# A change to a kernel

A Trainium2 kernel in raw Bass. Each change is traced through the code before it is run; then its result is given, and at the end why.

## The inputs

From the reference program:

~~~python
kernel_name = 'mk_decoder_preln_d1_seqx_r8_6795c0'
~~~

The reference program's inputs, by name, type and shape:

~~~text
x: float32 [128, 64, 128]
ctx_1024: float32 [128, 64, 128]
mask_BxS2_if1: int32 [128, 64]
L0_attn_Wq: float32 [128, 128]
L0_attn_Wk: float32 [128, 128]
L0_attn_Wv: float32 [128, 128]
L0_attn_Wo: float32 [128, 128]
L0_ffn_ln_scale: float32 [128]
L0_ffn_ln_bias: float32 [128]
L0_ffn_gate_w: float32 [8, 128]
L0_ffn_Wg: float32 [8, 128, 256]
L0_ffn_Wu: float32 [8, 128, 256]
L0_ffn_Wd: float32 [8, 256, 128]
L0_ffn_sWg: float32 [128, 256]
L0_ffn_sWu: float32 [128, 256]
L0_ffn_sWd: float32 [256, 128]
~~~

## The kernel

This version passes the check below. Parts that the changes do not touch are left out, as marked.

~~~python
import numpy as np
import concourse.bass as bass
from concourse import mybir
from contextlib import ExitStack
F32 = mybir.dt.float32
BF16 = mybir.dt.bfloat16
F32R = mybir.dt.float32r
I32 = mybir.dt.int32
ALU = mybir.AluOpType
ACT = mybir.ActivationFunctionType
AX = mybir.AxisListType.X
P = 128
SEQS, T, D = 128, 64, 128
# ... lines 14 to 31 left out
E, INTER, TOP = 8, 256, 2
CH = INTER // P
# ... lines 34 to 38 left out
UNROLL = 15
# ... lines 40 to 48 left out
EARLY_SUM, SUM_EVERY = PART_FIRST[1] + UNROLL - 1, 3
ROWS = sum(PART_ROWS)
ROW = D + 2
NOWHERE = 1 << 20
LAG = 6
E_RING = 6
TILE_BITS = 7
C_STEPS = 21
X_FIRST = 4 * GT
B_LOADS = 4
SET_ZERO, SET_DVE = 9, 8
Y_RING = 4
SB_ALIGN = 32
CONST = {"ident": P, "late": T, "cos": HALF, "turn": C * HALF, "row": RH, "half": C, "order": E, "before": P,
         "region": len(PARTS) * E, "place": GT * TOP, "upto": E * E, "tile": TILE_MAX, "tile_row": TILE_MAX}
CONST_AT = dict(zip(CONST, np.cumsum([0, *CONST.values()])[:-1].tolist()))
CONST_N = sum(CONST.values())
def shape_constants():
    c = np.zeros((P, CONST_N), np.float32)
    def part(name):
        return c[:, CONST_AT[name]:CONST_AT[name] + CONST[name]]
    p = np.arange(P)
    part("ident")[:] = np.eye(P)
    part("late")[:] = np.where((p % T)[:, None] < np.arange(T)[None, :], NEVER, 0.0)
    inv = np.float32(10000.0) ** (-np.arange(HALF, dtype=np.float32) / np.float32(HALF))
    ang = (p % T).astype(np.float32)[:, None] * inv[None, :].astype(np.float32)
    part("cos")[:] = np.cos(ang)
    part("turn")[:] = np.concatenate([-np.sin(ang), np.sin(ang)], axis=1)
    part("row")[:] = (p // DH % RH)[:, None] == np.arange(RH)[None, :]
    part("half")[:] = (p // T)[:, None] == np.arange(C)[None, :]
    part("order")[:] = np.arange(E, 0, -1)[None, :]
    part("before")[:] = p[:, None] < p[None, :]
    part("region")[:] = np.concatenate([at + np.arange(E) * r for at, r in zip(PART_AT, REGIONS)])[None, :]
    n = np.arange(GT * TOP)
    part("place")[:] = p[:, None] + (n // TOP * P + n % TOP * TOKENS)[None, :]
    part("upto")[:] = np.tril(np.ones((E, E))).reshape(1, -1)
    part("tile")[:] = np.concatenate([np.arange(m) for m in PART_TILES])[None, :]
    part("tile_row")[:] = np.concatenate([at // P + np.arange(m) for at, m in zip(PART_AT, PART_TILES)])[None, :]
    return c
def on(g):
    return not isinstance(g, int) or 0 <= g < GROUPS
def since(g, first):
    return not isinstance(g, int) or g >= first
def decoder_block(nc, x, ctx, mask, wq, wk, wv, wo, ln_scale, ln_bias, gate_w, wg, wu, wd, swg, swu, swd,
                  consts, out):
    routed = nc.dram_tensor("routed", [ROWS, ROW], F32, kind="Internal").ap()
    mixed = nc.dram_tensor("mixed", [TOP * TOKENS, D], F32, kind="Internal").ap()
    with ExitStack() as stack:
        def sb(name, shape, dt=F32):
            room_of[name] = -(-nc.sbuf_base // SB_ALIGN) * SB_ALIGN
            return stack.enter_context(nc.sbuf_tensor(name, shape, dt))
        def in_room_of(other, name, shape, dt):
            return nc.alloc_sbuf_tensor_at(name, shape, dt, offset=room_of[other])
        room_of = {}
        pair_x = stack.enter_context(nc.psum_tensor("pair_x", [P, PN], F32))
        pair_y = stack.enter_context(nc.psum_tensor("pair_y", [P, PN], F32))
        banks = [pair[:, n * 512:(n + 1) * 512] for pair in (pair_x, pair_y) for n in range(2)]\
# ... lines 106 to 112 stand in the diff
        wqkvT = sb("wqkvT", [P, 3 * D])
        woT = sb("woT", [P, D])
        gateT = sb("gateT", [P, E])
        gate_sum = sb("gate_sum", [P, E])
        lnp = sb("lnp", [P, 2])
        shared_up_w = sb("shared_up_w", [P, 2, INTER])
        shared_down_w = sb("shared_down_w", [P, CH, D])
        before = sb("before", [P, P], BF16)
        ones = sb("ones", [P, P], BF16)
        never = sb("never", [P, C, T], BF16)
        query = sb("query", [P, T], BF16)
        minus_half = sb("minus_half", [P, GT])
        epsilon = sb("epsilon", [P, GT])
        minus_one = sb("minus_one", [P, GT])
        def const(name):
            return con[:, CONST_AT[name]:CONST_AT[name] + CONST[name]]
        ident, late, cos, turn, row, halves, order = (
            const(n) for n in ("ident", "late", "cos", "turn", "row", "half", "order"))
        a_stat = sb("a_stat", [P, GT, 6])
        a_mv = sb("a_mv", [P, GT, 2])
        a_rs = sb("a_rs", [P, GT])
        a_nm = sb("a_nm", [P, GT])
        a_xn = sb("a_xn", [P, GT, D])
        a_xnT = sb("a_xnT", [P, GN])
        qk = sb("qk", [P, GT * 2 * D])
        rot = sb("rot", [P, GT * 2 * D])
        phi = sb("phi", [P, GT * 2 * D])
        qT = sb("qT", [P, 2, GN])
        KQ = sb("KQ", [P, E * 2 * INTER])
        Kt, Qt = (KQ[:, n * 2 * GN:(n + 1) * 2 * GN].rearrange("p (m n) -> p m n", m=2) for n in range(2))
        Vblk = sb("Vblk", [P, 2, GS, R, C, E9])
        Qblk = sb("Qblk", [P, RING, 2, RH, T])
        Am = sb("Am", [P, 2, 2, 2, RH, T])
        a_den = sb("a_den", [P, 2, R * C])
        a_rec = sb("a_rec", [P, 2, R * C])
        a_y = sb("a_y", [P, GT, D])
        a_yT = sb("a_yT", [P, GN])
        b_stat = sb("b_stat", [P, GT, 6])
        b_mv = sb("b_mv", [P, GT, 2])
        b_rs = sb("b_rs", [P, GT])
        b_nm = sb("b_nm", [P, GT])
        b_xn = sb("b_xn", [P, GT, D])
        ctxP = sb("ctxP", [P, GT, D])
        ctxD = sb("ctxD", [P, GS, D])
        maskB = sb("maskB", [P, GN], I32)
        ctxT = sb("ctxT", [P, 2, GN])
        mask_rows = sb("mask_rows", [P, SEQS // T, T], I32)
        bias = sb("bias", [P, SEQS // T, T], BF16)
        Kblk = sb("Kblk", [P, RING, 2, RH, T])
        Cblk = sb("Cblk", [P, 2, GS, 2, C, RH // 2, 2, E9])
        mx = sb("mx", [P, 2, 2 * R])
        Ex = sb("Ex", [P, 2, 2, 2, RH, T])
        ExT = sb("ExT", [P, 2, 2, R // 2, C, T])
        b_rec = sb("b_rec", [P, 2, R * C])
# ... lines 167 to 202 left out
        s_h = Vblk[:, :, :, :, :, :].rearrange("p m b r c e -> p (m b r c e)")[:, 0:2 * CH * GN]\
            .rearrange("p (m c n) -> p m c n", m=2, c=CH)
        WUP_N = E * 2 * INTER
        wup_hi = in_room_of("xfT", "wup_hi", [P, E, 2, INTER], F32R)
        wup_lo = in_room_of("KQ", "wup_lo", [P, E, 2, INTER], F32R)
        f_x = in_room_of("ExT", "f_x", [P, UNROLL, ROW], F32)
        f_xT_hi = in_room_of("phi", "f_xT_hi", [P, 3, P], F32R)
        f_xT_lo = in_room_of("qT", "f_xT_lo", [P, 3, P], F32R)
        s_x_hi = in_room_of("qk", "s_x_hi", [P, 2, GN], F32R)
        s_x_lo = in_room_of("rot", "s_x_lo", [P, 2, GN], F32R)
        shared_up_hi = in_room_of("a_xn", "shared_up_hi", [P, 2, INTER], F32R)
        shared_up_lo = in_room_of("a_xnT", "shared_up_lo", [P, 2, INTER], F32R)
        f_sg, f_h, f_hT = (room[:, n * 3 * INTER:(n + 1) * 3 * INTER].rearrange("p (m i) -> p m i", i=INTER)
                           for room, n in ((qk[:, :], 0), (rot[:, :], 0), (Am[:].rearrange("p m i s r n -> p (m i s r n)"), 0)))
        f_y = in_room_of("Ex", "f_y", [P, UNROLL, D], F32)
        y_in = Cblk[:].rearrange("p m b i c r q e -> p (m b i c r q e)")
        y_in2 = Kblk[:].rearrange("p m s r n -> p (m s r n)")
        names = """w_in x_in0 x_in1 x_in2 con_in s_in m_in ffw_in set_z set_ps set_cp set_ps2 set_d
            a_st a_ag a_pw a_rsd a_xnd a_xnT_ps a_xnTd a_qk_ps a_qkd a_v_ps a_vd a_r2 a_r1 a_mn a_ex a_ph
            a_qT_ps a_kT_ps a_qb a_qb0 a_s a_am a_av a_dn a_rc a_yd a_yT_ps a_yTd a_o a_x1
            b_st b_ag b_pw b_rsd b_xnd b_qT_ps b_qcd b_in b_cT_ps b_cTd b_bi b_kb b_cb b_s b_mx b_sb
            b_e b_eT_ps b_eTd b_av b_rc b_qt b_yd
            c_st c_ag c_pw c_rsd c_xf c_cp c_v1 c_v2 c_ve2 c_rsd2 c_xfT_ps c_xfTd c_lg_ps c_ch c_ex c_seld
            c_ps c_posd c_hitd c_atd c_read c_idxd c_tick c_sc0 c_sc1
            t_ch t_done t_spare t_padded
            s_xh s_xl s_up s_si s_hd s_dn s_ac
            f_xT_ps f_xTd f_xTl w_hi w_lo f_up f_si f_hd f_hT_ps f_hTd f_dn f_yd
            y_ad y_sum y_st""".split()
        S = {n: stack.enter_context(nc.semaphore(n)) for n in names}
        c_sc = [S["c_sc0"], S["c_sc1"]]
        f_in = [stack.enter_context(nc.semaphore(f"f_in{u}")) for u in range(UNROLL)]
        f_out = [stack.enter_context(nc.semaphore(f"f_out{u}")) for u in range(UNROLL)]
        y_ld = [stack.enter_context(nc.semaphore(f"y_ld{u}")) for u in range(Y_RING)]
        block = stack.enter_context(nc.Block())
        tok = x.rearrange("(t s) k d -> (s k) t d", s=2)
        tok_out = out.rearrange("(t s) k d -> (s k) t d", s=2)
        ctx_v = ctx.rearrange("b k d -> k b d")
        ctx_p = ctx.rearrange("(t s) k d -> (s k) t d", s=2)
        mixed_v = mixed.rearrange("(o t p) d -> o p t d", o=TOP, p=P)
        def group(i):
            return bass.ds(i * GT, GT)
        def steps(step):
            for s in range(-3, GROUPS + BEHIND + 1):
                step(s, s % 2)
        def pair_before(g, j):
            return (g, j - 1) if j else (g - 1, NP - 1)
        def s_before(s, n):
            return isinstance(s, int) and s < n
        def s_is_last(s):
            return isinstance(s, int) and s == GROUPS + BEHIND - 1
        def shared_of(s, k):
            return (s - SHARED_FROM) * GS + k - 2 if isinstance(s, int) else -GS
        def routed_slots(slot):
            for n in range(TILE_MAX + LAG):
                slot(*divmod(n, UNROLL))
# ... lines 258 to 265 stand in the diff
        def _(sp):
            sp.dma_start(X[:, 0:GT, :], tok[:, 0:GT, :]).then_inc(S["x_in0"], 16)
            sp.dma_start(con[:, :], consts).then_inc(S["con_in"], 16)
            for n, w in enumerate((wq, wk, wv, wo)):
                sp.dma_start(a_xn[:, n, :], w).then_inc(S["w_in"], 16)
            sp.dma_start(b_xn[0:E, 0, :], gate_w).then_inc(S["w_in"], 16)
            sp.dma_start(lnp[:, 0:1], ln_scale.rearrange("(d a) -> d a", a=1)).then_inc(S["w_in"], 16)
            sp.dma_start(lnp[:, 1:2], ln_bias.rearrange("(d a) -> d a", a=1)).then_inc(S["w_in"], 16)
            sp.dma_start(X[:, GT:X_FIRST, :], tok[:, GT:X_FIRST, :]).then_inc(S["x_in1"], 16)
            def load_ctx(j):
                sp.dma_start(ctxP[:, :, :], ctx_p[:, group(j), :]).then_inc(S["b_in"], 16)
                for half in range(2):
                    sp.dma_start(ctxD[half * T:(half + 1) * T, :, :],
                                 ctx_v[:, bass.ds(j * GS, GS), :]).then_inc(S["b_in"], 16)
                sp.dma_start(maskB[:, :], mask[bass.ds(j * GS, GS), :].rearrange("b k -> (b k)")
                             .rearrange("(o n) -> o n", o=1).to_broadcast([P, GN])).then_inc(S["b_in"], 16)
            for half in range(2):
                sp.dma_start(mask_rows[half * T:(half + 1) * T, :, :], mask.rearrange("(n p) k -> p n k", p=T))\
                    .then_inc(S["m_in"], 16)
            load_ctx(0)
            sp.dma_start(X[:, X_FIRST:TILES, :], tok[:, X_FIRST:TILES, :]).then_inc(S["x_in2"], 16)
            for n, w in enumerate((swg, swu)):
                sp.dma_start(shared_up_w[:, n, :], w).then_inc(S["s_in"], 16)
            sp.dma_start(shared_down_w[:, :, :], swd.rearrange("(c i) d -> i c d", c=CH)).then_inc(S["s_in"], 16)
            sp.wait_ge(S["set_z"], 2)
            sp.wait_ge(S["set_d"], SET_DVE)
            for at, r, spare in zip(PART_AT, REGIONS, PART_SPARE):
                sp.dma_start(routed[at + E * r:at + E * r + spare * P, :].rearrange("(n p) f -> p n f", p=P),
                             pad[:, :].rearrange("p (o f) -> p o f", o=1).to_broadcast([P, spare, ROW]))\
                    .then_inc(S["t_spare"], 16)
            with sp.Fori(1, GROUPS) as j:
                sp.wait_ge(S["con_in"], 16)
                sp.wait_ge(S["b_cT_ps"], j)
                sp.wait_ge(S["b_cb"], 4 * j)
                sp.wait_ge(S["b_cTd"], j)
                load_ctx(j)
            sp.wait_ge(S["a_s"], NP * GROUPS)
            sp.wait_ge(S["b_s"], NP * GROUPS)
            for n, w in enumerate((wg, wu)):
                sp.dma_start(wup[:, :, n, :], w.rearrange("e d i -> d e i")).then_inc(S["ffw_in"], 16)
            for c in range(CH):
                sp.dma_start(wdn[:, :, c, :],
                             wd[:, c * P:(c + 1) * P, :].rearrange("e i d -> i e d")).then_inc(S["ffw_in"], 16)
            def pad_lists(part):
                for e in range(E):
                    first = PART_AT[part] + e * REGIONS[part]
                    n = part * E + e
                    at = sp.value_load(t_pad[0:1, n:n + 1], min_val=first, max_val=first + REGIONS[part] - P)
                    sp.dma_start(routed[bass.ds(at, P), :], pad[:, :]).then_inc(S["t_padded"], 16)
            def load_tile(n):
                t, u = divmod(n, UNROLL)
                at = sp.value_load(t_row[0:1, n:n + 1], min_val=0, max_val=ROWS - P)
                if t:
                    sp.wait_ge(f_out[u], 16 * t)
                sp.dma_start(f_x[:, u, :], routed[bass.ds(at, P), :]).then_inc(f_in[u], 16)
# ... lines 321 to 338 left out
            for n in range(UNROLL):
                load_tile(n)
            pad_lists(1)
            for n in range(UNROLL, TILE_MAX):
# ... lines 343 to 345 left out
                if n == EARLY_SUM:
                    for u in range(UNROLL):
# ... lines 348 to 355 left out
            for u in range(UNROLL):
# ... lines 357 to 361 left out
        def _(pe):
            pe.wait_ge(S["con_in"], 16)
            pe.wait_ge(S["w_in"], 7 * 16)
            for n in range(4):
                pe.transpose(banks[0][:, n * D:(n + 1) * D], a_xn[:, n, :], ident)
            pe.transpose(banks[1][:, 0:E], b_xn[0:E, 0, :], ident[0:E, 0:E]).then_inc(S["set_ps"], 1)
# ... lines 368 to 371 left out
            def a_norm_T(f, d):
# ... lines 373 to 377 left out
                for t in range(GT):
                    ins = pe.transpose(banks[FRONT0][:, t * P:(t + 1) * P], a_xn[:, t, :], ident)
                ins.then_inc(S["a_xnT_ps"], 1)
            def a_project(f, h):
# ... lines 382 to 386 left out
                for m, bank in enumerate((FRONT1, FRONT0)):
                    for t in range(2):
                        n = 2 * m + t
                        ins = pe.matmul(banks[bank][:, t * 2 * D:(t + 1) * 2 * D], a_xnT[:, n * P:(n + 1) * P],
                                        wqkvT[:, 0:2 * D], start=True, stop=True)
                    ins.then_inc(S["a_qk_ps"], 1)
            def a_project_v(f):
                pe.wait_ge(S["a_qkd"], 2 * f + 1)
                for b in range(GS):
                    for c in range(C):
                        ins = pe.matmul(banks[FRONT1][c * T:(c + 1) * T, b * T:(b + 1) * T],
                                        a_xnT[:, b * T:(b + 1) * T],
                                        wqkvT[:, 2 * D:3 * D].rearrange("p (i c x) -> p c i x", i=2, c=C)[:, c],
                                        start=True, stop=True)
                ins.then_inc(S["a_v_ps"], 1)
            def turned_T(bank, a):
                v = rot[:, :].rearrange("p (t a d) -> p t a d", t=GT, a=2)
                w = phi[:, :].rearrange("p (t a d) -> p t a d", t=GT, a=2)
                for t in range(GT):
                    out_t = banks[bank][:, t * P:(t + 1) * P]
                    pe.matmul(out_t, v[:, t, a, :], ident, start=True, stop=False, is_transpose=True)
                    ins = pe.matmul(out_t, w[:, t, a, :], ident, start=False, stop=True, is_transpose=True)
# ... lines 409 to 498 left out
            def a_out_T(h, f, d):
# ... lines 500 to 504 left out
                for t in range(GT):
                    ins = pe.transpose(banks[FRONT0][:, t * P:(t + 1) * P], a_y[:, t, :], ident)
                ins.then_inc(S["a_yT_ps"], 1)
            def a_out(h, f):
# ... lines 509 to 513 left out
                for t in range(GT):
                    ins = pe.matmul(banks[FRONT1][:, t * D:(t + 1) * D], a_yT[:, t * P:(t + 1) * P], woT[:, :],
                                    start=True, stop=True)
                ins.then_inc(S["a_o"], 1)
            def b_ctx_T(h, a):
# ... lines 519 to 523 left out
                for b in range(GS // 2):
                    ins = pe.transpose(banks[FRONT1][:, b * P:(b + 1) * P], ctxP[:, b, :], ident)
                ins.then_inc(S["b_cT_ps"], 1)
            def b_norm_T(h, f):
# ... lines 528 to 530 left out
                for t in range(GT):
                    ins = pe.transpose(banks[FRONT1][:, t * P:(t + 1) * P], b_xn[:, t, :], ident)
                ins.then_inc(S["b_qT_ps"], 1)
            def b_probs_T(b, j, a, a_j):
# ... lines 535 to 539 left out
                for s in range(2):
                    for rp in range(R // 2):
                        ins = pe.transpose(banks[s][:, rp * P:(rp + 1) * P],
                                           Ex[:, j % 2, rp // 2, s, rp % 2 * 2:rp % 2 * 2 + 2, :]
                                           .rearrange("p r n -> p (r n)"), ident)
# ... lines 545 to 562 left out
            def c_norm_T(c, h, par):
# ... lines 564 to 566 left out
                for t in range(GT):
                    ins = pe.transpose(banks[FRONT1][:, t * P:(t + 1) * P], c_row[:, par, t, 0, 0:D], ident)
# ... lines 569 to 595 left out
            def s_up(i):
# ... lines 597 to 602 left out
                for c in range(CH):
                    if i:
                        pe.wait_ge(S["s_hd"], CH * i + c - 1)
                    for m in range(2):
                        for n, (w_part, x_part) in enumerate(((shared_up_hi, s_x_hi), (shared_up_hi, s_x_lo),
                                                              (shared_up_lo, s_x_hi))):
                            ins = pe.matmul(banks[S_UP[c][m]][:, :], w_part[:, m, c * P:(c + 1) * P],
                                            x_part[:, i % 2, :], start=(n == 0), stop=(n == 2))
                    ins.then_inc(S["s_up"], 1)
            def s_down(i):
# ... lines 613 to 617 left out
                for t in range(GT):
                    for c in range(CH):
                        ins = pe.matmul(banks[S_O[i % 2]][:, t * D:(t + 1) * D], s_h[:, i % 2, c, t * P:(t + 1) * P],
# ... lines 621 to 644 left out
                    a_project_v(f)
                if on(b):
                    b_probs_T(b, 0, a, 1)
                if on(a):
                    a_values(a, 0, par)
                if s_is_last(s) and on(d):
                    c_positions(d, h)
                if on(h):
                    a_out(h, f)
                shared(s, 2)
                scores(a, b, 2, par)
                shared(s, 3)
                if on(a):
                    a_values(a, 1, par)
                if not s_is_last(s) and on(d):
                    c_positions(d, h)
                if on(f):
                    a_k_T(f, h, d)
                shared(s, 4)
                if on(c):
                    c_norm_T(c, h, odd)
                if on(b):
                    b_probs_T(b, 1, a, 2)
                if on(f):
                    a_q_T(f, h, c)
                if on(b):
                    b_values(b, 0, par)
                shared(s, 5)
                shared(s, 6)
                if on(b):
                    b_values(b, 1, par)
                scores(a, b, 3, par)
                if on(a):
                    a_values(a, 2, par)
                if on(b):
                    b_probs_T(b, 2, a, 3)
                if on(c):
                    c_logits(c, f, d)
                if on(a):
                    a_values(a, 3, par)
                shared(s, 7)
                if on(h):
                    b_norm_T(h, f)
            def shared(s, k):
                i = shared_of(s, k)
                if i in range(GROUPS):
                    s_up(i)
                if i in range(1, GROUPS + 1):
                    s_down(i - 1)
            steps(step)
            pe.wait_ge(S["s_ac"], GROUPS)
            pe.wait_ge(S["ffw_in"], (2 + CH) * 16)
            pe.wait_ge(S["w_lo"], 1 + E)
            pe.wait_ge(S["t_done"], 1)
# ... lines 699 to 718 stand in the diff
                for c in range(CH):
                    ins = pe.transpose(banks[F_HT[(t * UNROLL + u) % 2]][:, c * P:(c + 1) * P],
                                       f_h[:, u % 3, c * P:(c + 1) * P], ident)
                ins.then_inc(S["f_hT_ps"], 1)
            def tile_down(t, u, e):
                n = t * UNROLL + u
                pe.wait_ge(S["f_hTd"], n + 1)
                if n >= 2:
                    pe.wait_ge(S["f_yd"], n - 1)
                for c in range(CH):
                    ins = pe.matmul(banks[F_O[n % 2]][:, 0:D], f_hT[:, u % 3, c * P:(c + 1) * P],
                                    wdn[:, bass.ds(e, 1), c, :].rearrange("p o d -> p (o d)"),
                                    start=(c == 0), stop=(c == CH - 1))
                ins.then_inc(S["f_dn"], 1)
            def slot(t, u):
                ready, oldest = tile_of(t, u, 2), tile_of(t, u, LAG)
                if tile_of(t, u, 0):
                    tile_T(t, u)
                if ready:
                    tile_up(*ready, expert_of(ready))
                if tile_of(t, u, 1):
                    load_expert(*tile_of(t, u, 1))
                if oldest:
                    tile_down(*oldest, expert_of(oldest))
                if tile_of(t, u, 4):
                    hidden_T(*tile_of(t, u, 4))
            experts = [pe.alloc_register(f"expert{n}") for n in range(E_RING)]
            routed_slots(slot)
        @block.scalar
        def _(act):
            act.wait_ge(S["set_ps"], 1)
            act.copy(wqkvT[:, :], banks[0][:, 0:3 * D]).then_inc(S["set_cp"], 1)
            act.copy(woT[:, :], banks[0][:, 3 * D:4 * D]).then_inc(S["set_cp"], 1)
            act.wait_ge(S["set_ps2"], 1)
            act.mul(gate_sum[:, :], banks[1][:, E:2 * E], -1.0).then_inc(S["set_cp"], 1)
            def normalise(i, src, rs, nm, dst, s_rs, s_xn):
                act.wait_ge(s_rs, i + 1)
                for t in range(GT):
                    act.activation(dst(t), src(t), ACT.Identity, bias=nm[:, t:t + 1], scale=rs[:, t:t + 1]).then_inc(s_xn, 1)
            def x_tile(i):
                return lambda t: X[:, bass.ds(i * GT + t, 1), :].rearrange("p o d -> p (o d)")
            def a_norm(f):
                if since(f, 1):
                    act.wait_ge(S["a_xnT_ps"], f)
                normalise(f, x_tile(f), a_rs, a_nm, lambda t: a_xn[:, t, :], S["a_rsd"], S["a_xnd"])
            def a_norm_evac(f):
                act.wait_ge(S["a_xnT_ps"], f + 1)
                act.copy(a_xnT[:, :], banks[FRONT0][:, :]).then_inc(S["a_xnTd"], 1)
            def a_qk_evac(f):
                if since(f, 1):
                    act.wait_ge(S["a_ph"], 2 * f)
                for m, bank in enumerate((FRONT1, FRONT0)):
                    act.wait_ge(S["a_qk_ps"], 2 * f + m + 1)
                    act.copy(qk[:, m * GN:(m + 1) * GN], banks[bank][:, :]).then_inc(S["a_qkd"], 1)
            def a_v_evac(f, par):
# ... lines 774 to 778 left out
                for c in range(C):
                    rows = slice(c * T, (c + 1) * T)
                    act.copy(Vblk[rows, par, :, :, c, 0:DH],
                             banks[FRONT1][rows, :].rearrange("p (b r e) -> p b r e", r=R, e=DH))\
                        .then_inc(S["a_vd"], 1)
            def a_exp(f):
                for m, (bank, s_T) in enumerate(((FRONT1, S["a_qT_ps"]), (FRONT0, S["a_kT_ps"]))):
# ... lines 786 to 790 left out
            def a_out_evac(h):
                act.wait_ge(S["a_yT_ps"], h + 1)
                act.copy(a_yT[:, :], banks[FRONT0][:, :]).then_inc(S["a_yTd"], 1)
# ... lines 794 to 812 left out
            def b_norm_evac(h, par):
# ... lines 814 to 816 left out
                act.copy(Qt[:, par, :], banks[FRONT1][:, :]).then_inc(S["b_qcd"], 1)
# ... lines 818 to 821 left out
            def b_probs_evac(b, j):
# ... lines 823 to 825 left out
                act.copy(ExT[:, j % 2].rearrange("p s r c q -> p (s r c q)"), pair_x[:, :]).then_inc(S["b_eTd"], 1)
            def c_norm(c, par):
                if since(c, 2):
                    act.wait_ge(c_sc[par], 16 * TOP * GT // 2 * (c - par))
                normalise(c, x_tile(c), c_rs, c_nm, lambda t: c_row[:, par, t, 0, 0:D], S["c_rsd"], S["c_xf"])
            def c_norm_evac(c, par):
                act.wait_ge(S["c_xfT_ps"], c + 1)
                act.copy(xfT[:, c * GN:(c + 1) * GN], banks[FRONT1][:, :]).then_inc(S["c_xfTd"], 1)
            def c_second_row(c, par):
                act.wait_ge(S["c_xf"], GT * c + GT)
                act.copy(c_row[:, par, :, 1, 0:D], c_row[:, par, :, 0, 0:D]).then_inc(S["c_cp"], 1)
# ... lines 837 to 840 left out
            def s_high(i):
# ... lines 842 to 846 left out
                act.copy(s_x_hi[:, i % 2, :], xfT[:, i * GN:(i + 1) * GN]).then_inc(S["s_xh"], 1)
            def s_silu(i):
                for c in range(CH):
# ... lines 850 to 852 left out
                    act.activation(s_sg[:, c, :], banks[S_UP[c][0]][:, :], ACT.Silu).then_inc(S["s_si"], 1)
# ... lines 854 to 890 left out
                if on(b):
                    b_probs_evac(b, 0)
                if on(h):
                    b_context(h, odd, 1)
                if shared_of(s, 4) + 1 in range(GROUPS):
                    s_high(shared_of(s, 4) + 1)
                if on(b):
                    b_exp(b, 1)
                if on(c):
                    c_norm(c, odd)
                if on(a):
                    a_mask(a, 2)
                if on(e):
                    a_norm(e)
                if shared_of(s, 4) in range(GROUPS):
                    s_silu(shared_of(s, 4))
                if shared_of(s, 5) + 1 in range(GROUPS):
                    s_high(shared_of(s, 5) + 1)
                if on(c):
                    c_norm_evac(c, odd)
                if shared_of(s, 5) in range(GROUPS):
                    s_silu(shared_of(s, 5))
                if shared_of(s, 6) in range(GROUPS):
                    s_silu(shared_of(s, 6))
                if on(b):
                    b_probs_evac(b, 1)
                if on(f):
                    a_exp(f)
                if on(b):
                    b_exp(b, 2)
                if shared_of(s, 6) + 1 in range(GROUPS):
                    s_high(shared_of(s, 6) + 1)
                if on(a):
                    a_mask(a, 3)
                if on(c):
                    c_second_row(c, odd)
                if on(h):
                    b_norm(h)
                if shared_of(s, 7) + 1 in range(GROUPS):
                    s_high(shared_of(s, 7) + 1)
                if shared_of(s, 7) in range(GROUPS):
                    s_silu(shared_of(s, 7))
                if on(b):
                    b_probs_evac(b, 2)
                if on(h):
                    b_norm_evac(h, odd)
                if on(b):
                    b_exp(b, 3)
                if on(c):
                    c_exp(c)
            steps(step)
            act.wait_ge(S["s_ac"], GROUPS)
            def tile_T_evac(t, u):
                n = t * UNROLL + u
# ... lines 945 to 954 stand in the diff
            def slot(t, u):
                for stage, back in ((tile_T_evac, 0), (tile_silu, 2), (tile_end, LAG)):
                    tile = tile_of(t, u, back)
                    if tile:
                        stage(*tile)
            routed_slots(slot)
            for i in range(EARLY, GROUPS):
                act.wait_ge(S["y_sum"], i + 1)
                act.dma_start(tok_out[:, group(i), :], X[:, group(i), :]).then_inc(S["y_st"], 16)
        @block.gpsimd
        def _(pool):
            pool.memset(rot[:, 0:P], 1.0).then_inc(S["set_z"], 1)
            pool.memset(pad[:, :], 0.0).then_inc(S["set_z"], 1)
            pool.memset(ones[:, :], 1.0).then_inc(S["set_z"], 1)
            pool.memset(minus_half[:, :], -0.5).then_inc(S["set_z"], 1)
            pool.memset(epsilon[:, :], LN_EPS).then_inc(S["set_z"], 1)
            pool.memset(minus_one[:, :], -1.0).then_inc(S["set_z"], 1)
            pool.memset(Vblk[:, :, :, :, :, :], 0.0).then_inc(S["set_z"], 1)
            pool.memset(Cblk[:], 0.0).then_inc(S["set_z"], 1)
            def carry_wait(u):
                return pool.tensor_tensor(tick[:, u:u + 1], minus_half[:, 0:1], minus_half[:, 0:1], ALU.add)
            rows = row.rearrange("p (s r o) -> p s r o", s=1, o=1).to_broadcast([P, 2, RH, T])
            def rsqrt(i, mv, rs, nm, s_ag, s_pw, s_rs, s_xn):
                pool.wait_ge(s_ag, GT * i + GT)
                if since(i, 1):
                    pool.wait_ge(s_xn, GT * i)
                pool.tensor_tensor(rs[:, :], mv[:, :, 1], epsilon[:, :], ALU.add).then_inc(s_pw, 1)
                pool.tensor_tensor(nm[:, :], mv[:, :, 0], minus_one[:, :], ALU.mult).then_inc(s_pw, 1)
                pool.wait_ge(s_pw, 3 * i + 2)
                pool.tensor_tensor(rs[:, :], rs[:, :], minus_half[:, :], ALU.pow).then_inc(s_pw, 1)
                pool.wait_ge(s_pw, 3 * i + 3)
                pool.tensor_tensor(nm[:, :], nm[:, :], rs[:, :], ALU.mult).then_inc(s_rs, 1)
            def c_variance(c):
                pool.wait_ge(S["c_rsd"], c + 1)
                pool.tensor_tensor(c_rs2[:, :], c_mv[:, :, 1], c_rs[:, :], ALU.mult).then_inc(S["c_v1"], 1)
                pool.wait_ge(S["c_v1"], c + 1)
                pool.tensor_tensor(c_rs2[:, :], c_rs2[:, :], c_rs[:, :], ALU.mult).then_inc(S["c_v2"], 1)
                pool.wait_ge(S["c_v2"], c + 1)
                pool.tensor_tensor(c_rs2[:, :], c_rs2[:, :], epsilon[:, :], ALU.add).then_inc(S["c_ve2"], 1)
                pool.wait_ge(S["c_ve2"], c + 1)
                pool.tensor_tensor(c_rs2[:, :], c_rs2[:, :], minus_half[:, :], ALU.pow).then_inc(S["c_rsd2"], 1)
            def build(dst, src, j):
                both = src[:, 2 * j * T:2 * (j + 1) * T].rearrange("p (s r n) -> p s r n", s=2, r=1)
                return pool.tensor_tensor(dst[:, j, :, :, :], both.to_broadcast([P, 2, RH, T]), rows, ALU.mult)
            def a_block(g, j, par):
                if j == 1:
                    pool.wait_ge(S["a_ph"], 2 * g + 1)
                if since(g, 1):
                    pool.wait_ge(S["a_s"], NP * (g - 1) + j + 1)
                build(Qblk, qT[:, par, :], j).then_inc(S["a_qb"], 1)
            def b_block(g, j, par):
                if j == 0:
                    pool.wait_ge(S["b_cTd"], g + 1)
                if since(g, 1):
# ... lines 1009 to 1033 left out
            def split_shared_weights():
# ... lines 1035 to 1039 left out
                pool.tensor_tensor(shared_up_lo[:, :, :], shared_up_w[:, :, :], shared_up_hi[:, :, :], ALU.subtract)\
                    .then_inc(S["w_lo"], 1)
            def split_weights(e):
                pool.wait_ge(S["ffw_in"], (2 + CH) * 16)
                pool.wait_ge(S["s_up"], CH * (WUP_N // GN))
                pool.tensor_copy(wup_hi[:, e, :, :], wup[:, e]).then_inc(S["w_hi"], 1)
                pool.wait_ge(S["w_hi"], e + 2)
                pool.tensor_tensor(wup_lo[:, e, :, :], wup[:, e], wup_hi[:, e, :, :], ALU.subtract).then_inc(S["w_lo"], 1)
# ... lines 1048 to 1111 left out
            def tile_scatter(t, u):
                pool.wait_ge(S["f_yd"], t * UNROLL + u + 1)
                pool.indirect_dma_start(mixed[:, :],
                                        bass.IndirectOffsetOnAxis(ap=f_x[:, u, D + 1:D + 2].bitcast(I32), axis=0),
# ... lines 1116 to 1123 left out
        def _(dve):
# ... lines 1125 to 1144 left out
            def a_feature(f, par):
# ... lines 1146 to 1149 left out
                for m, (bank, dst) in enumerate(((FRONT1, qT[:, par, :]), (FRONT0, Kt[:, par, :]))):
# ... lines 1151 to 1187 left out
            def b_shift(b, j):
# ... lines 1189 to 1194 left out
                dve.tensor_tensor(Ex[:, j % 2].rearrange("p i s r n -> p (i s r) n"), scores,
                                  mx[:, j % 2, :].rearrange("p (r o) -> p r o", o=1).to_broadcast([P, 2 * R, T]),
                                  ALU.subtract).then_inc(S["b_sb"], 1)
# ... lines 1198 to 1223 left out
            def c_softmax(c):
# ... lines 1225 to 1229 left out
                chain(dve.tensor_tensor(c_p[:, :, :], per_expert(gate_sum[:, :]), c_p[:, :, :], ALU.subtract), 2)
# ... lines 1231 to 1245 left out
            def c_weights(d, par):
# ... lines 1247 to 1256 left out
                dve.tensor_tensor(c_row[:, par, :, :, D].rearrange("p t n -> p n t"), c_best[:, :, :],
                                  c_m[:, :].rearrange("p (o t) -> p o t", o=1).to_broadcast([P, TOP, GT]), ALU.mult)
                chain(dve.tensor_copy(c_row[:, par, :, :, D + 1:ROW].bitcast(I32).rearrange("p t n o -> p t (n o)"),
# ... lines 1260 to 1284 left out
            def tiles_per_expert():
                dve.wait_ge(S["c_read"], GROUPS)
                link(dve.tensor_copy(t_pad[:, :], c_base[0:1, :]))
                link(dve.tensor_tensor(t_cnt[:, :], c_base[0:1, :], const("region")[0:1, :], ALU.subtract))
# ... lines 1289 to 1296 left out
            def tiles(stage):
                for part, (first, count) in enumerate(zip(PART_FIRST, PART_TILES)):
# ... lines 1299 to 1310 left out
                    else:
                        link(dve.tensor_tensor(t_st[:, here], const("tile_row")[0:1, here], t_st[:, here], ALU.subtract))
# ... lines 1313 to 1317 left out
            def s_low(i):
# ... lines 1319 to 1321 left out
                dve.tensor_tensor(s_x_lo[:, i % 2, :], xfT[:, i * GN:(i + 1) * GN], s_x_hi[:, i % 2, :], ALU.subtract)\
# ... lines 1323 to 1403 left out
                    s_add(shared_of(s, 3) - 1)
                if shared_of(s, 5) + 1 in range(GROUPS):
                    s_low(shared_of(s, 5) + 1)
                if shared_of(s, 4) in range(1, GROUPS + 1):
                    s_add(shared_of(s, 4) - 1)
                if not s_is_last(s) and on(d):
                    c_weights(d, par)
                if shared_of(s, 5) in range(GROUPS):
                    s_hidden(shared_of(s, 5))
                if on(a):
                    a_divide(a, 0)
                if shared_of(s, 6) + 1 in range(GROUPS):
                    s_low(shared_of(s, 6) + 1)
                if on(b):
                    b_divide(b, 0)
                if on(f):
                    a_feature(f, odd)
                    a_first_block(f, odd)
                if on(s + 3) and (not s_before(s, -2)):
                    a_statistics(s + 3)
                if shared_of(s, 6) in range(GROUPS):
                    s_hidden(shared_of(s, 6))
                if on(b):
                    b_shift(b, 3)
                if shared_of(s, 5) in range(1, GROUPS + 1):
                    s_add(shared_of(s, 5) - 1)
                if shared_of(s, 7) + 1 in range(GROUPS):
                    s_low(shared_of(s, 7) + 1)
                if on(c):
                    c_softmax(c)
                if shared_of(s, 7) in range(GROUPS):
                    s_hidden(shared_of(s, 7))
                if shared_of(s, 6) in range(1, GROUPS + 1):
                    s_add(shared_of(s, 6) - 1)
                if shared_of(s, 7) in range(1, GROUPS + 1):
                    s_add(shared_of(s, 7) - 1)
            a_statistics(0)
            dve.wait_ge(S["set_z"], 2)
            dve.memset(pad[:, D + 1:D + 2].bitcast(I32), NOWHERE).then_inc(S["set_d"], 1)
            dve.wait_ge(S["con_in"], 16)
            dve.tensor_copy(before[:, :], const("before")).then_inc(S["set_d"], 1)
            dve.tensor_copy(never[:, :, :], late.rearrange("p (o n) -> p o n", o=1).to_broadcast([P, C, T]))\
                .then_inc(S["set_d"], 1)
            dve.tensor_tensor(query[:, :], ident[:, 0:T], ident[:, T:2 * T], ALU.add).then_inc(S["set_d"], 1)
            dve.tensor_copy(c_base[:, :], const("region")).then_inc(S["set_d"], 1)
            dve.tensor_copy(c_place[:, :, :].rearrange("p t n -> p (t n)"), const("place")).then_inc(S["set_d"], 1)
            dve.wait_ge(S["w_in"], 7 * 16)
            dve.wait_ge(S["set_ps"], 1)
            dve.tensor_scalar(gateT[:, :], banks[1][:, 0:E], lnp[:, 0:1], None, ALU.mult).then_inc(S["set_d"], 1)
            dve.tensor_scalar(rot[:, P:P + E], banks[1][:, 0:E], lnp[:, 1:2], None, ALU.mult).then_inc(S["set_d"], 1)
            dve.wait_ge(S["set_cp"], 3)
            steps(step)
            def tile_low(t, u):
                n = t * UNROLL + u
# ... lines 1458 to 1468 stand in the diff
                dve.tensor_copy(f_hT[:, u % 3, :], banks[F_HT[(t * UNROLL + u) % 2]][:, 0:INTER]).then_inc(S["f_hTd"], 1)
            def mixed_sum(i, o):
                u = i % Y_RING
                xs = X[:, group(i), :].rearrange("p t d -> p (t d)")
                if o == 0:
                    dve.wait_ge(y_ld[u], 32 * (i // Y_RING + 1))
                    dve.tensor_tensor(xs, xs, y_in[:, u * GN:(u + 1) * GN], ALU.add).then_inc(S["y_ad"], 1)
                else:
                    dve.wait_ge(S["y_ad"], i + 1)
                    dve.tensor_tensor(xs, xs, y_in2[:, u * GN:(u + 1) * GN], ALU.add).then_inc(S["y_sum"], 1)
            def slot(t, u):
                for stage, back in ((tile_low, 0), (hidden_evac, 5), (hidden, 2)):
                    tile = tile_of(t, u, back)
                    if tile:
                        stage(*tile)
                i, rest = divmod(t * UNROLL + u - EARLY_SUM + 1, SUM_EVERY)
                if i in range(EARLY) and rest < TOP:
                    mixed_sum(i, rest)
            routed_slots(slot)
            for i in range(EARLY, GROUPS):
                for o in range(TOP):
                    mixed_sum(i, o)
_INS = ["x", "ctx_1024", "mask_BxS2_if1", "L0_attn_Wq", "L0_attn_Wk", "L0_attn_Wv", "L0_attn_Wo", "L0_ffn_ln_scale",
        "L0_ffn_ln_bias", "L0_ffn_gate_w", "L0_ffn_Wg", "L0_ffn_Wu", "L0_ffn_Wd", "L0_ffn_sWg", "L0_ffn_sWu",
        "L0_ffn_sWd"]
def kernel(**inputs):
    import numpy as _np
    import concourse.bacc as _bacc
    from concourse import mybir as _mybir
    from concourse.bass_utils import run_bass_kernel_spmd as _run
    nc = _bacc.Bacc("TRN2", target_bir_lowering=False, num_devices=1)
    arrays, args = {}, []
    for name in _INS:
        a = _np.ascontiguousarray(inputs[name])
        arrays[f"in_{name}"] = a
        args.append(nc.dram_tensor(f"in_{name}", a.shape, _mybir.dt.from_np(a.dtype), kind="ExternalInput").ap())
    a = shape_constants()
    arrays["shape_constants"] = a
    args.append(nc.dram_tensor("shape_constants", a.shape, _mybir.dt.from_np(a.dtype), kind="ExternalInput").ap())
    args.append(nc.dram_tensor("block_out", (SEQS, T, D), _mybir.dt.float32, kind="ExternalOutput").ap())
    decoder_block(nc, *args)
    r = _run(nc, [arrays], core_ids=[0])
    return r.results[0]["block_out"]
~~~

## The check

Each version is built for the chip and then run in the instruction-level simulator with its race detector on. The run must end, and the outputs must be finite and agree with the reference within bounds. A version can fail by a data race, a semaphore race, a deadlock, NaN or inf, wrong values, a read of memory that it has not written, or a refusal by the build. The simulator fills memory that was never written with NaN and refuses most reads of bytes that still belong to an earlier tile.

## Change 1, to the kernel above

~~~diff
--- before.py
+++ after.py
@@ -106,7 +106,7 @@
             + [stack.enter_context(nc.psum_tensor(f"bank{n}", [P, 512], F32)) for n in range(4, 8)]
         A_O, B_O, FRONT0, FRONT1 = 4, 5, 6, 7
         S_UP, S_O = ((0, 1), (2, 3)), (4, 5)
-        F_UP, F_HT, F_X, F_O = (0, 1, 2), (3, 4), 6, (5, 7)
+        F_UP, F_HT, F_X, F_O = (0, 1), (3, 4), (2, 6), (5, 7)
         X = sb("X", [P, TILES, D])
         xfT = sb("xfT", [P, TOKENS])
         con = sb("con", [P, CONST_N])
@@ -258,8 +258,6 @@
         def tile_of(t, u, back):
             n = t * UNROLL + u - back
             return divmod(n, UNROLL) if 0 <= n < TILE_MAX else None
-        def is_first(t, u):
-            return t == 0 and u == 0
         def turns_of(u, tiles):
             return len(range(u, tiles, UNROLL))
         @block.sync
@@ -699,20 +697,23 @@
             def tile_T(t, u):
                 n = t * UNROLL + u
                 pe.wait_ge(f_in[u], 16 * t + 16)
-                if not is_first(t, u):
-                    pe.wait_ge(S["f_xTl"], n)
-                pe.transpose(banks[F_X][:, 0:P], f_x[:, u, 0:D], ident).then_inc(S["f_xT_ps"], 1)
+                if n >= 2:
+                    pe.wait_ge(S["f_xTl"], n - 1)
+                pe.transpose(banks[F_X[n % 2]][:, 0:P], f_x[:, u, 0:D], ident).then_inc(S["f_xT_ps"], 1)
             def load_expert(t, u):
                 at = t_expert[0:1, bass.ds(t * UNROLL + u, 1)]
                 pe.reg_load(experts[(t * UNROLL + u) % E_RING], at)
             def expert_of(tile):
                 return pe.snap(experts[(tile[0] * UNROLL + tile[1]) % E_RING], min_val=0, max_val=E - 1)
             def tile_up(t, u, e):
-                pe.wait_ge(S["f_xTl"], t * UNROLL + u + 1)
-                for n, (x_part, w_part) in enumerate(((f_xT_hi, wup_hi), (f_xT_lo, wup_hi), (f_xT_hi, wup_lo))):
-                    ins = pe.matmul(banks[F_UP[u % 3]][:, :], x_part[:, u % 3, :],
+                n = t * UNROLL + u
+                pe.wait_ge(S["f_xTl"], n + 1)
+                if n >= 2:
+                    pe.wait_ge(S["f_hd"], n - 1)
+                for k, (x_part, w_part) in enumerate(((f_xT_hi, wup_hi), (f_xT_lo, wup_hi), (f_xT_hi, wup_lo))):
+                    ins = pe.matmul(banks[F_UP[n % 2]][:, :], x_part[:, u % 3, :],
                                     w_part[:, bass.ds(e, 1), :, :].rearrange("p o m i -> p (o m i)"),
-                                    start=(n == 0), stop=(n == 2))
+                                    start=(k == 0), stop=(k == 2))
                 ins.then_inc(S["f_up"], 1)
             def hidden_T(t, u):
                 pe.wait_ge(S["f_hd"], t * UNROLL + u + 1)
@@ -945,10 +946,10 @@
                 act.wait_ge(S["f_xT_ps"], n + 1)
                 if since(t, 1) or u >= 3:
                     act.wait_ge(S["f_up"], n - 2)
-                act.copy(f_xT_hi[:, u % 3, :], banks[F_X][:, 0:P]).then_inc(S["f_xTd"], 1)
+                act.copy(f_xT_hi[:, u % 3, :], banks[F_X[n % 2]][:, 0:P]).then_inc(S["f_xTd"], 1)
             def tile_silu(t, u):
                 act.wait_ge(S["f_up"], t * UNROLL + u + 1)
-                act.activation(f_sg[:, u % 3, :], banks[F_UP[u % 3]][:, 0:INTER], ACT.Silu).then_inc(S["f_si"], 1)
+                act.activation(f_sg[:, u % 3, :], banks[F_UP[(t * UNROLL + u) % 2]][:, 0:INTER], ACT.Silu).then_inc(S["f_si"], 1)
             def tile_end(t, u):
                 act.wait_ge(S["f_dn"], t * UNROLL + u + 1)
                 act.activation(f_y[:, u, :], banks[F_O[(t * UNROLL + u) % 2]][:, 0:D], ACT.Copy, scale=f_x[:, u, D:D + 1]).then_inc(S["f_yd"], 1)
@@ -1458,11 +1459,11 @@
                 dve.wait_ge(S["f_xTd"], n + 1)
                 if since(t, 1) or u >= 3:
                     dve.wait_ge(S["f_up"], n - 2)
-                dve.tensor_tensor(f_xT_lo[:, u % 3, :], banks[F_X][:, 0:P], f_xT_hi[:, u % 3, :], ALU.subtract)\
+                dve.tensor_tensor(f_xT_lo[:, u % 3, :], banks[F_X[n % 2]][:, 0:P], f_xT_hi[:, u % 3, :], ALU.subtract)\
                     .then_inc(S["f_xTl"], 1)
             def hidden(t, u):
                 dve.wait_ge(S["f_si"], t * UNROLL + u + 1)
-                dve.tensor_tensor(f_h[:, u % 3, :], f_sg[:, u % 3, :], banks[F_UP[u % 3]][:, INTER:2 * INTER],
+                dve.tensor_tensor(f_h[:, u % 3, :], f_sg[:, u % 3, :], banks[F_UP[(t * UNROLL + u) % 2]][:, INTER:2 * INTER],
                                   ALU.mult).then_inc(S["f_hd"], 1)
             def hidden_evac(t, u):
                 dve.wait_ge(S["f_hT_ps"], t * UNROLL + u + 1)
~~~

### Trace

1. Hunks in order.
 - Bank table: `F_UP` goes from banks (0, 1, 2) to (0, 1). `F_X` goes from bank 6 to (2, 6). `F_HT` (3, 4) and `F_O` (5, 7) stay.
 - `is_first` is removed.
 - PE `tile_T`: the wait on `f_xTl` drops from n to n - 1, for n >= 2, and the output bank is `F_X[n % 2]`.
 - PE `tile_up`: new wait `f_hd >= n - 1` for n >= 2, bank `F_UP[n % 2]`, inner counter renamed `k`.
 - ACT `tile_T_evac` and `tile_silu`: source banks follow n % 2.
 - DVE `tile_low` and `hidden`: source banks follow n % 2.

2. Bank sets. Up {0, 1}, X {2, 6}, HT {3, 4}, O {5, 7}: all eight banks, no overlap. Banks 0 to 3 are halves of `pair_x` and `pair_y`, each 512 fp32 wide, so one 2 KiB bank each. The matmul writes 512 fp32 and the transpose 128, so each stays within one bank.

3. Parity. `UNROLL` is 15, so u % 2 and n % 2 differ once t = 1. Tile 15 has t = 1, u = 0, n = 15. PE writes `F_UP[15 % 2]` = bank 1, ACT reads `F_UP[(t * UNROLL + u) % 2]` = bank 1, DVE the same. For X, all three use `n % 2`, giving bank 6; DVE's `n = t * UNROLL + u` is printed, ACT's also. Tile 14 used bank 0 for up and bank 2 for X, so alternation holds across the wrap. The SBUF slots still use u % 3, which equals n % 3 because 15 is a multiple of 3.

4. The renamed counter. In `tile_up`, `n` is now the tile and `k` the pass. `start=(k == 0), stop=(k == 2)` gives start on the first of three and stop on the last. The bank index `n % 2` is fixed over the three matmuls, so the accumulation group stays in one bank and clears only that bank's bits. No other group is open there.

5. X bank reuse: can `tile_T(n)` overwrite a bank that ACT or DVE still reads? n = 0 writes bank 2 and n = 1 writes bank 6, with no wait on `f_xTl`. n = 2 writes bank 2 and waits `f_xTl >= 1`. The first increment comes from `tile_low(0)`, which reads bank 2 after `dve.wait_ge(S["f_xTd"], n + 1)`, so the ACT copy of tile 0 is also complete. n = 15 waits 14: tiles 0 to 13 are lowered, and tile 13 was the last user of bank 6. The last tile follows the same formula. ACT and DVE reads of one bank are ordered by `f_xTd`, so no collision arises between them.

6. Up bank reuse. `tile_up(2)` writes bank 0 after `f_hd >= 1`. `hidden(0)` produces that count after `dve.wait_ge(S["f_si"], ... + 1)`, so both the ACT silu and the DVE multiply have left bank 0. `tile_up(15)` waits 14: tile 13, last user of bank 1, is finished. `tile_up(1)` writes bank 1 while bank 0 is being read, which is a different bank. The old three-bank scheme was covered by DVE order: `tile_low(n)` in slot n follows `hidden(n - 3)` in slot n - 1. With two banks `hidden(n - 2)` comes after `tile_low(n)` in the slot, so the new wait is needed and present.

7. Does the new `f_hd` wait close a cycle? In PE slot m the order is T(m), up(m-2), load_expert(m-1), down(m-6), hidden_T(m-4). up(m-2) waits `f_hd >= m - 3`, meaning hidden(m-4), which DVE runs in slot m-2. Before it DVE needs low(m-2), which needs ACT evac(m-2), which needs T(m-2) from PE slot m-2 and `f_up >= m - 4`, that is up(m-5) from PE slot m-3. It also needs hidden_evac(m-7), from hidden_T(m-7) in PE slot m-3. ACT silu(m-4) needs up(m-4), PE slot m-2; the earlier ACT `tile_end(m-9)` needs down(m-9), PE slot m-3. Every PE event lies in slot m-2 or earlier. With m = 4: up(2) waits `f_hd >= 1`, hidden(0) runs in DVE slot 2 and needs only T(2) and up(0), both issued in PE slot 2. No cycle.

8. Could `mixed_sum` on DVE break this? It follows hidden in its slot, so hidden(m-4) waits only for sums in slots up to m-3. The old `tile_T(m)` waited for low(m-1), hence for sums in slots up to m-2. PE therefore depends on fewer sums than before. `hidden_T(m-4)` already waited for the same `f_hd` count later in the slot. The SP lines for the early sums are left out, but no dependence on them is tightened beyond the old one. In the drain slots up(TILE_MAX-1) falls in slot TILE_MAX+1, and hidden(TILE_MAX-3) falls in DVE slot TILE_MAX-1; both are within the `TILE_MAX + LAG` slots.

9. What else did the stronger `f_xTl >= n` wait protect?
 - `f_xT_hi` and `f_xT_lo`, three deep: evac(n) and low(n) wait `f_up >= n - 2`, so up(n-3) has finished reading. At n = 3 that is 1.
 - `f_sg`: silu(n) waits up(n), and up(n) waits low(n), which follows hidden(n-3) on DVE. Now `f_hd` covers it directly too.
 - `f_h`: hidden(n) waits silu(n), hence up(n) in PE slot n+2; hidden_T(n-3) is in PE slot n+1. The Trainium skill's TensorE page states that MATMULs start and complete in program order, and transposes are MATMULs, so that read is over.
 - HT banks: hidden_T(n) in slot n+4 follows down(n-2), which waits `f_hTd >= n - 1`. This releases its bank from evac(n-2).
 - `f_x[:, u]`: its reload waits `f_out[u]`, downstream of `f_yd`, downstream of the transpose.

10. First use of bank 2. It moved from up(2) to T(0), so ACT and DVE may still be behind. The earlier users are S_UP[1][0] and the pair_y work before it. PE waits `S["s_ac"] >= GROUPS` first. `act.activation(s_sg..., banks[S_UP[c][0]]` reads bank 2 at c = 1; the hidden product follows through `s_hd`, then `s_down`, then `s_ac`. Attention readers likely come earlier still: the shared stage places `s_x_hi` over `qk` and `s_h` over `Vblk`, so it begins after self-attention. The `s_hidden`, `s_add` and `s_down` wait lines are left out; by the printed names the chain is producer to consumer. Bank 6, a FRONT bank, was first used by T(0) behind the same entry waits and now by T(1), later.

11. Semaphores. `f_xTl` and `f_hd` are incremented by DVE alone, in tile order, and never cleared in the printed lines. All waits are monotone thresholds, and with DVE the only source no count can be met by another source. `is_first` has its only printed use in the removed condition; no other printed line calls it.

12. Weighing. Both bank rings are two deep and each has a release wait of count n - 1 on the last reader. The riskiest new access is `tile_up(n)` into the bank of tile n - 2, closed by `pe.wait_ge(S["f_hd"], n - 1)`; next is the early write of bank 2, closed by the `s_ac` wait. The arithmetic is unchanged. What remains is risk in left-out lines, such as another use of `is_first` or of `F_X`. The forecast is that the version passes.

Verdict before the run: it passes the check (chance of passing: 92 in 100).

### Result

The version passed the check. It also gave the right result on a Trainium2 chip.

## Why change 1 passed

A near version failed with a data race:

~~~text
PsumBankConflict: PSUM bank conflict (core 0): Activation READ(bank6) and the earlier PE WRITE(bank6) both use PSUM bank 6, partitions 0-31, and nothing orders them: the earlier instruction is PE instruction #7496 and engine Activation is only synchronized with PE instructions through #7495.
Prior Instruction I-11198 :  PE Matmult wait:S[f_in1]>=16 out=[dt.float32@bank6_set+128:[[512, 128], [1, 128]]] in=[dt.float32@con_set:[[718, 128], [1, 128]], dt.float32@f_x_51_set+130:[[1950, 128], [1, 128]]] start_tensor_calc=True stop_tensor_calc=True is_transpose=True tile_size=(128, 128) tile_position=(0, 0)  update:S[f_xT_ps]++1
[cut]
~~~

From that version to this one:

~~~diff
--- before.py
+++ after.py
@@ -107,5 +107,5 @@
         A_O, B_O, FRONT0, FRONT1 = 4, 5, 6, 7
         S_UP, S_O = ((0, 1), (2, 3)), (4, 5)
-        F_UP, F_HT, F_X, F_O = (0, 1, 2), (3, 4), 6, (5, 7)
+        F_UP, F_HT, F_X, F_O = (0, 1), (3, 4), (2, 6), (5, 7)
         X = sb("X", [P, TILES, D])
         xfT = sb("xfT", [P, TOKENS])
@@ -259,6 +259,4 @@
             n = t * UNROLL + u - back
             return divmod(n, UNROLL) if 0 <= n < TILE_MAX else None
-        def x_half(n):
-            return banks[F_X][:, n % 2 * P:(n % 2 + 1) * P]
         def turns_of(u, tiles):
             return len(range(u, tiles, UNROLL))
@@ -702,5 +700,5 @@
                 if n >= 2:
                     pe.wait_ge(S["f_xTl"], n - 1)
-                pe.transpose(x_half(n), f_x[:, u, 0:D], ident).then_inc(S["f_xT_ps"], 1)
+                pe.transpose(banks[F_X[n % 2]][:, 0:P], f_x[:, u, 0:D], ident).then_inc(S["f_xT_ps"], 1)
             def load_expert(t, u):
                 at = t_expert[0:1, bass.ds(t * UNROLL + u, 1)]
@@ -709,9 +707,12 @@
                 return pe.snap(experts[(tile[0] * UNROLL + tile[1]) % E_RING], min_val=0, max_val=E - 1)
             def tile_up(t, u, e):
-                pe.wait_ge(S["f_xTl"], t * UNROLL + u + 1)
-                for n, (x_part, w_part) in enumerate(((f_xT_hi, wup_hi), (f_xT_lo, wup_hi), (f_xT_hi, wup_lo))):
-                    ins = pe.matmul(banks[F_UP[u % 3]][:, :], x_part[:, u % 3, :],
+                n = t * UNROLL + u
+                pe.wait_ge(S["f_xTl"], n + 1)
+                if n >= 2:
+                    pe.wait_ge(S["f_hd"], n - 1)
+                for k, (x_part, w_part) in enumerate(((f_xT_hi, wup_hi), (f_xT_lo, wup_hi), (f_xT_hi, wup_lo))):
+                    ins = pe.matmul(banks[F_UP[n % 2]][:, :], x_part[:, u % 3, :],
                                     w_part[:, bass.ds(e, 1), :, :].rearrange("p o m i -> p (o m i)"),
-                                    start=(n == 0), stop=(n == 2))
+                                    start=(k == 0), stop=(k == 2))
                 ins.then_inc(S["f_up"], 1)
             def hidden_T(t, u):
@@ -946,8 +947,8 @@
                 if since(t, 1) or u >= 3:
                     act.wait_ge(S["f_up"], n - 2)
-                act.copy(f_xT_hi[:, u % 3, :], x_half(n)).then_inc(S["f_xTd"], 1)
+                act.copy(f_xT_hi[:, u % 3, :], banks[F_X[n % 2]][:, 0:P]).then_inc(S["f_xTd"], 1)
             def tile_silu(t, u):
                 act.wait_ge(S["f_up"], t * UNROLL + u + 1)
-                act.activation(f_sg[:, u % 3, :], banks[F_UP[u % 3]][:, 0:INTER], ACT.Silu).then_inc(S["f_si"], 1)
+                act.activation(f_sg[:, u % 3, :], banks[F_UP[(t * UNROLL + u) % 2]][:, 0:INTER], ACT.Silu).then_inc(S["f_si"], 1)
             def tile_end(t, u):
                 act.wait_ge(S["f_dn"], t * UNROLL + u + 1)
@@ -1459,9 +1460,9 @@
                 if since(t, 1) or u >= 3:
                     dve.wait_ge(S["f_up"], n - 2)
-                dve.tensor_tensor(f_xT_lo[:, u % 3, :], x_half(n), f_xT_hi[:, u % 3, :], ALU.subtract)\
+                dve.tensor_tensor(f_xT_lo[:, u % 3, :], banks[F_X[n % 2]][:, 0:P], f_xT_hi[:, u % 3, :], ALU.subtract)\
                     .then_inc(S["f_xTl"], 1)
             def hidden(t, u):
                 dve.wait_ge(S["f_si"], t * UNROLL + u + 1)
-                dve.tensor_tensor(f_h[:, u % 3, :], f_sg[:, u % 3, :], banks[F_UP[u % 3]][:, INTER:2 * INTER],
+                dve.tensor_tensor(f_h[:, u % 3, :], f_sg[:, u % 3, :], banks[F_UP[(t * UNROLL + u) % 2]][:, INTER:2 * INTER],
                                   ALU.mult).then_inc(S["f_hd"], 1)
             def hidden_evac(t, u):
~~~

The easiest place to break is the transpose of tile n + 1, which PE may now issue while ACT and DVE still read tile n. The near version had the same early release, `pe.wait_ge(S["f_xTl"], n - 1)`, but put both tiles in bank 6 through `x_half(n)`.

Its message names a PE write with `wait:S[f_in1]>=16` and output `bank6_set+128`. That is the transpose of tile 1 into the second half. ACT was synchronized only through PE #7495, likely the transpose of tile 0, so the read is likely ACT's copy of tile 0. The columns were disjoint and the bank was shared. The message applies the rule per bank and partitions, and the Trainium skill's PSUM page states it per bank and 32-partition quadrant, disjoint columns included.

Here `F_X = (2, 6)` with `banks[F_X[n % 2]]` places neighbouring tiles in different banks. Reuse comes two tiles later, after `tile_low(n - 2)`, which itself follows ACT's copy through `f_xTd`.

Bank 2 was taken from the up ring, so `tile_up(n)` now reuses the bank of tile n - 2. `pe.wait_ge(S["f_hd"], n - 1)` covers `hidden(n - 2)`, and that covers the silu through `f_si`. No run shows the version without that wait.

The trace in hindsight. The forecast was right. Step 5 decided it, with step 6 for the up ring. Recounted: the transpose of tile 15 waits for 14, which covers tile 13, the last user of bank 6; `tile_up(15)` waits for `f_hd` 14 and uses bank 1. In step 7, `hidden(m-4)` runs in DVE slot m-2 and needs nothing from PE after slot m-2, so there is no cycle.

Step 10 rested partly on left-out lines: the wait lines of `s_hidden`, `s_add` and `s_down`, and an inference from buffer placement that attention had ended. The pass settles, for the simulator, the first use of bank 2 and whether `is_first` had an unseen use. The chip run shows a right result there, not that every schedule is ordered.

To carry over. When a PSUM buffer is double-buffered so that PE writes one half while ACT or DVE reads the other, check that the halves lie in different banks. If a bank is taken from another ring, check that the shortened ring waits for its last reader.
